# A change to a kernel

A Trainium2 kernel in raw Bass. Each change is traced through the code before it is run; then its result is given, and at the end why.

## The inputs

From the reference program:

~~~python
kernel_name = 'mk_lm_tower_d1_tok_ids768_r4_e3adf7'
~~~

The reference program's inputs, by name, type and shape:

~~~text
x: int32 [32, 128]
itok_BS_0_4999: int32 [32, 128]
mask_BS_i0_1: int32 [32, 128]
pos_BS: int32 [32, 128]
L0_tok_word_table: float32 [30522, 192]
L0_tok_domain_table: float32 [1250, 128]
L0_tok_pos_table: float32 [128, 192]
L0_tok_type_table: float32 [2, 192]
L0_tok_proj_w: float32 [192, 128]
L0_tok_proj_b: float32 [192]
L0_tok_ln_gamma: float32 [192]
L0_tok_ln_beta: float32 [192]
L0_attn_Wqr: float32 [192, 192]
L0_attn_Wqi: float32 [192, 192]
L0_attn_Wkr: float32 [192, 192]
L0_attn_Wki: float32 [192, 192]
L0_attn_Wv: float32 [192, 192]
L0_ffn_ln1_w: float32 [192]
L0_ffn_ln1_b: float32 [192]
L0_ffn_ln2_w: float32 [192]
L0_ffn_ln2_b: float32 [192]
L0_ffn_attn_qkv_w: float32 [192, 576]
L0_ffn_attn_qkv_b: float32 [576]
L0_ffn_attn_proj_w: float32 [192, 192]
L0_ffn_attn_proj_b: float32 [192]
L0_ffn_w_g: float32 [192, 8]
L0_ffn_exp_fc_w: float32 [8, 192, 768]
L0_ffn_exp_fc_b: float32 [8, 1, 768]
L0_ffn_exp_proj_w: float32 [8, 768, 192]
L0_ffn_exp_proj_b: float32 [8, 1, 192]
~~~

## The kernel

This version passes the check below. Parts that the changes do not touch are left out, as marked.

~~~python
from contextlib import ExitStack
import concourse.bass as bass
from concourse import mybir
F32 = mybir.dt.float32
F32R = mybir.dt.float32r
BF16 = mybir.dt.bfloat16
I32 = mybir.dt.int32
U32 = mybir.dt.uint32
ALU = mybir.AluOpType
ACT = mybir.ActivationFunctionType
AX = mybir.AxisListType
SEQS, SEQ, HID = 32, 128, 192
REST = HID - 128
TOKENS = SEQS * SEQ
HEADS, HEAD_DIM = 12, 16
GROUP = 4
GROUPS = SEQS // GROUP
BLOCKS = 3
JOBS = GROUP * BLOCKS
EXPERTS, TOPK, FF = 8, 2, 768
FF_CHUNKS = FF // 128
CAP = (TOPK * 5 * TOKENS) // (4 * EXPERTS)
CAP += CAP % 2
SLOTS = EXPERTS * CAP
CAP_TILES = CAP // 128
CHUNKS = [(0, 4), (4, 4), (8, 2)]
# ... lines 27 to 56 left out
class Phase:
# ... lines 58 to 65 left out
        self.pv_done = sem(f"{name}_pv_done")
# ... lines 67 to 70 left out
        self.step = {}
        self.sem, self.name = sem, name
    def named(self, what):
        if what not in self.step:
            self.step[what] = self.sem(f"{self.name}_{what}")
# ... lines 76 to 101 left out
def tower_kernel(nc, ids, kinds, word_table, domain_table, pos_table, kind_rows, domain_w, mag_qk, mag_v,
                 causal_qk, causal_qk_b, causal_v, ln_cols, rows, out_w, gate_w, fc_w, fc_b, pj_w, pj_b, out):
    ctx = ExitStack()
    with ctx:
        def sb(name, shape, dt=F32):
            return ctx.enter_context(nc.sbuf_tensor(name, shape, dt))
        def pb(name, shape):
# ... lines 109 to 116 stand in the diff
        resid = sb("resid", [128, SEQS, HID])
        xin = sb("xin", [128, SEQS, HID])
        logits = sb("logits", [128, SEQS, EXPERTS])
        ident = sb("ident", [128, 128])
        causal = sb("causal", [128, 128])
        zeros = sb("zeros", [128, HID])
# ... lines 123 to 125 left out
        w_hi = sb("w_hi", [128, 2, 3, 384], F32R)
        w_lo = sb("w_lo", [128, 2, 3, 384], F32R)
# ... lines 128 to 133 left out
        q_hi = sb("q_hi", [128, BLOCKS, GROUP, 128], F32R)
        q_lo = sb("q_lo", [128, BLOCKS, GROUP, 128], F32R)
        k_hi = sb("k_hi", [128, BLOCKS, GROUP, 2, 128], F32R)
        k_lo = sb("k_lo", [128, BLOCKS, GROUP, 2, 128], F32R)
# ... lines 138 to 140 left out
        vals = sb("vals", [128, GROUP, HEADS, 32])
# ... lines 142 to 151 left out
        work = sb("work", [128, 4096])
# ... lines 153 to 168 left out
        kind_hot = z_t[0:3, 1, :]
        gate_t = work[0:EXPERTS, 1536:2048]
        ctxn_t = work[:, 2048:2304].rearrange("p (c t) -> p c t", c=2)
        out_b = work[:, 2304:2304 + HID]
# ... lines 173 to 182 stand in the diff
        choice = sb("choice", [128, TOPK, SEQS])
        hot = scratch[:, 2, :].bitcast(BF16).rearrange("p (t e) -> p t e", e=EXPERTS)
        rank_e = work[:, 768:1280].rearrange("p (t e) -> p t e", e=EXPERTS)
# ... lines 186 to 193 stand in the diff
        mag = Phase(sem, "mag", front_fills_magnitude, back_turns, prep_fills_embedding, 2)
        cau = Phase(sem, "cau", front_fills_causal, back_fills_causal, prep_fills, 1)
        ring_full = [sem(f"ring_full{i}") for i in range(RING)]
        ring_free = [sem(f"ring_free{i}") for i in range(RING)]
        last = GROUPS - 1
# ... lines 199 to 216 left out
        zero_filled = sem("zero_filled")
# ... lines 218 to 224 left out
        z_kept = sem("z_kept")
        z_used = sem("z_used")
        raw = probs[:, :, :, :].rearrange("p j h k -> p (j h k)")
        def raw_weights(m):
# ... lines 229 to 235 stand in the diff
        hidden = raw.rearrange("p (u f t) -> p u f t", u=2, f=FF_CHUNKS)
# ... lines 237 to 252 stand in the diff
        fc_high = sem("fc_high")
        pj_loaded = [sem(f"pj_loaded{u}") for u in range(2)]
# ... lines 255 to 261 stand in the diff
        ex_high = sem("ex_high")
        FC_RING = 3
        fc_full = [sem(f"fc_full{i}") for i in range(FC_RING)]
        gelu_done = [sem(f"gelu_done{i}") for i in range(FC_RING)]
        y_full = [sem(f"y_full{i}") for i in range(2)]
        y_free = [sem(f"y_free{i}") for i in range(2)]
        y_stored = [sem(f"y_stored{i}") for i in range(OUT_RING)]
        rows_taken = [sem(f"rows_taken{i}") for i in range(TAKE_RING)]
# ... lines 270 to 275 stand in the diff
        @blk.sync
        def _(sp):
            n = 0
            def load(dst, src, done=const_loaded):
                sp.dma_start(dst, src).then_inc(done, 16)
# ... lines 281 to 292 left out
            for w_src, v_src, done, after in ((mag_qk, mag_v, mag_w_loaded, None),
# ... lines 294 to 296 left out
                if after is not None:
                    sp.wait_ge(mag.named("kinds_done"), GROUPS)
                load(raw_qk[:, 0, :, :], w_src[0:128, :, :], done)
                load(raw_qk[0:REST, 1, :, :], w_src[128:HID, :, :], done)
                load(raw_qk[REST:128, 1, :, :], w_src[128:HID, :, :], done)
                load(raw_v[:, 0, :], v_src[0:128, :], done)
                load(raw_v[0:REST, 1, :], v_src[128:HID, :], done)
# ... lines 304 to 318 stand in the diff
                    sp.wait_ge(raw_split, e + 1)
                    for dst, rows_ in ((raw_fc[:, 0, :], slice(0, 128)), (raw_fc[0:REST, 1, :], slice(128, HID)),
# ... lines 321 to 340 stand in the diff
            gp.memset(zeros[:, :], 0.0).then_inc(const_made, 1)
            gp.memset(half[:, :], -0.5)
            gp.memset(kind_hot[:, :], 1.0)
            gp.memset(ident[:, :], 0.0)
            gp.memset(causal[:, :], 0.0)
            gp.iota(kind_sc[:, 0:1], pattern=[[0, 1]], base=-1, channel_multiplier=2,
                    allow_small_or_imprecise_dtypes=True)
            gp.iota(kind_sc[:, 1:2], pattern=[[0, 1]], base=1, channel_multiplier=-1,
                    allow_small_or_imprecise_dtypes=True)
# ... lines 350 to 357 stand in the diff
                             pattern=[[-1, 128]], channel_multiplier=1)
            gp.affine_select(out=below[:, :], in_=below[:, :], compare_op=ALU.is_gt, fill=0.0, base=0,
                             pattern=[[1, 128]], channel_multiplier=-1)
            gp.affine_select(out=causal[:, :], in_=causal[:, :], compare_op=ALU.is_ge, fill=MASKED, base=0,
                             pattern=[[-1, 128]], channel_multiplier=1)
            gp.memset(vals[:, :, :, HEAD_DIM:HEAD_DIM + 1], 1.0).then_inc(ident_ready, 1)
            pool.wait_ge(const_loaded, CONST)
            def power(n, src, dst, eps, p, name, base):
                k = p.named(name + "_eps")
                gp.tensor_scalar(dst, src, eps, None, ALU.add).then_inc(k, 1)
                pool.wait_ge(k, n + 1)
                gp.tensor_tensor(dst, dst, half[:, 0:dst.shape[1]], ALU.pow).then_inc(p.named(name), 1)
            def gathers(g):
                pool.wait_ge(mag.named("emb_affine0"), g + 1)
                gp.tensor_copy(id_now[:, :, :], id_all[:, :, bass.ds(GROUP * g, GROUP)]).then_inc(id_copied, 1)
                pool.wait_ge(id_copied, g + 1)
                apart(pool)
                for table, dst, done, i in ((domain_table, got_dom, dom_got, 1), (word_table, got_word, word_got, 0),
                                            (pos_table, got_pos, pos_got, 2)):
                    for s in range(GROUP):
                        gp.indirect_dma_start(dst[:, s, :], None, table[:, :],
                                              bass.IndirectOffsetOnAxis(id_now[:, i, s:s + 1], 0)
                                              ).then_inc(done, 16)
            def embedding_norms(g):
# ... lines 382 to 385 left out
                apart(pool)
                power(g, moments[:, :, 1], rstd[:, 1, :], LN_EPS, mag, "x_rstd", 0)
            def negate_max_roots(g):
                for s in range(GROUP):
                    pool.wait_ge(mag.named("max_root_done"), GROUP * g + s + 1)
# ... lines 391 to 424 stand in the diff
                apart(pool)
                power(n, moments[:, :, 1], rstd[:, 0, :], LN_EPS, cau, "first_rstd", 0)
                k = cau.named("second_var")
                pool.wait_ge(cau.named("first_rstd"), n + 1)
                gp.tensor_tensor(rstd[:, 2, :], moments[:, :, 1], rstd[:, 0, :], ALU.mult).then_inc(k, 1)
                pool.wait_ge(k, 2 * n + 1)
                gp.tensor_tensor(rstd[:, 3, :], rstd[:, 2, :], rstd[:, 0, :], ALU.mult).then_inc(k, 1)
# ... lines 432 to 434 left out
            def negate_max(g):
                for s in range(GROUP):
                    pool.wait_ge(cau.scores_free, 2 * (JOBS * g + 3 * s + 3) + 2)
                    apart(pool)
                    gp.tensor_scalar(neg_max[:, s, :], row_max[:, s, :], -0.25, None,
                                     ALU.mult).then_inc(cau.neg_max_done, 1)
            def z_scale(g, s):
                n = GROUP * g + s
                pool.wait_ge(cau.named("z_moments"), n + 1)
                apart(pool)
                power(n, z_moments[:, 1:2], rstd[:, 4, 0:1], LN_EPS, cau, "z_rstd", 0)
            def keep_z(g, s):
                n = GROUP * g + s
                pool.wait_ge(z_ready, n + 1)
                gp.tensor_copy(xin[:, n, :], z[:, s % 2, :]).then_inc(z_kept, 1)
# ... lines 450 to 464 left out
            with pool.Fori(1, GROUPS - 1, 1) as g:
                one_pass(mag_loop, g)
            one_pass(mag_last, GROUPS - 1)
            one_pass(bridge, 0)
            with pool.Fori(1, GROUPS - 1, 1) as g:
# ... lines 470 to 478 stand in the diff
                pe.sem_inc(ring_free[i], 1)
            for p in (mag, cau):
                pe.sem_inc(p.scores_free, 2)
                pe.sem_inc(p.pv_done, 2)
                pe.sem_inc(p.ctx_copied, 1)
            def transpose(dst, src, n=128):
                return pe.transpose(dst, src, ident[0:n, 0:n])
            def split_product(dst, x, w_cols, v):
                pairs = ((x[0], w_cols[0]), (x[0], w_cols[1]), (x[1], w_cols[0]), (x[2], w_cols[2]),
# ... lines 488 to 496 left out
            def fill(p, g, f, place, d):
                i, n = place
                kind, s = f
# ... lines 500 to 507 left out
                elif kind == "proj":
# ... lines 509 to 511 left out
                    col = slice(128 * b, 128 * b + 128)
# ... lines 513 to 581 left out
            def values_product(p, gb, j, d):
# ... lines 583 to 591 left out
                last.then_inc(p.pv_done, 1)
# ... lines 593 to 603 left out
            pe.wait_ge(const_loaded, CONST)
# ... lines 605 to 612 left out
            with pe.Fori(1, GROUPS - 1, 1) as g:
                one_pass(cau_loop, g)
            one_pass(cau_last, GROUPS - 1)
            one_pass(tail, GROUPS)
            pe.wait_ge(hot_ready, 1)
# ... lines 618 to 623 stand in the diff
                pe.sem_inc(pj_used[i], 1)
            for i in range(FC_RING):
                pe.sem_inc(gelu_done[i], 1)
            for c in range(3):
# ... lines 628 to 634 stand in the diff
                    transpose(ps_x[i][:, 0:128], slot_x[c][:, t - t0, 0:128])
# ... lines 636 to 642 stand in the diff
                for t in (t0 + nt - 2, t0 + nt - 1):
                    pe.wait_ge(ex_turn_free[t % 2], e * (CAP_TILES // 2) + t // 2 + 2)
                tok = slice(0, 128 * nt)
                for f_ in range(FF_CHUNKS):
# ... lines 647 to 656 stand in the diff
                if c == 0:
                    pe.wait_ge(pj_loaded[u], 16 * r + 16)
                for i in range(FC_RING):
                    pe.wait_ge(gelu_done[i], e * 6 + 2 * c + 3)
                for t in range(t0, t0 + nt):
                    i, n = t % 2, e * (CAP_TILES // 2) + t // 2
                    pe.wait_ge(y_free[i], n + 1)
                    tok = slice(128 * (t - t0), 128 * (t - t0) + 128)
                    for f_ in range(FF_CHUNKS):
# ... lines 666 to 685 stand in the diff
            def split_weights_high(loaded, done, m):
                act.wait_ge(loaded, 6 * 16)
                raw_qk, raw_v = raw_weights(m)
                sc.activation(w_hi[:, :, 0:m, :], raw_qk, ACT.Copy).then_inc(done, 1)
                sc.activation(v_hi[:, :, :], raw_v, ACT.Copy).then_inc(done, 1)
            def fill(p, f, place, d):
                i, n = place
                kind, s = f
                src = ps_ring[:, i, :]
# ... lines 695 to 698 left out
                if kind == "xT":
                    two = slice(256 * s, 256 * s + 256)
                    by_chunk = src.rearrange("p (s c t) -> p c s t", s=2, c=2)
                    if p is mag:
                        sc.activation(x_hi[:, :, two].rearrange("p c (s t) -> p c s t", s=2), by_chunk,
                                      ACT.Copy).then_inc(p.high_done, 1)
# ... lines 705 to 713 left out
                elif kind == "proj":
# ... lines 715 to 719 left out
                    if p is mag:
                        sc.activation(dst, view, ACT.Copy).then_inc(p.high_done, 1)
# ... lines 722 to 766 left out
            def copy_ctx(p, gb, s):
                act.wait_ge(p.pv_done, JOBS * gb + 3 * s + 3 + 2)
                sc.activation(ctx_t[:, :, :], ps_ctx[:, 0:384].rearrange("p (b q) -> p b q", b=3),
                              ACT.Copy).then_inc(p.ctx_copied, 1)
# ... lines 771 to 795 left out
            act.wait_ge(const_loaded, CONST)
# ... lines 797 to 803 left out
            with act.Fori(1, GROUPS - 1, 1) as g:
                one_pass(cau_loop, g)
            one_pass(cau_last, GROUPS - 1)
# ... lines 807 to 817 stand in the diff
                    i, n = t % 2, e * (CAP_TILES // 2) + t // 2
                    act.wait_ge(ex_turn_full[i], n + 1)
                    if t > 0:
                        act.wait_ge(ex_turn_free[(t - 1) % 2], e * (CAP_TILES // 2) + (t - 1) // 2 + 2)
                    else:
                        act.wait_ge(ex_turn_free[1], e * (CAP_TILES // 2) + 1)
                    sc.activation(x_full[:, 0, 0:128], ps_x[i][:, 0:128], ACT.Identity, bias=ln_c[:, 6:7],
                                  scale=ln_c[:, 4:5])
                    sc.activation(x_full[:, 1, 0:128], ps_x[i][:, 128:256], ACT.Identity, bias=ln_c[:, 7:8],
                                  scale=ln_c[:, 5:6]).then_inc(ex_whole, 1)
            def gelus(e, c):
                nt = CHUNKS[c][1]
                for f_ in range(FF_CHUNKS):
                    i = f_ % FC_RING
                    act.wait_ge(fc_full[i], e * 6 + 2 * c + f_ // FC_RING + 1)
# ... lines 833 to 848 stand in the diff
            f = lambda a: a.bitcast(F32)
            def split_weights_low(loaded, high, done, m):
                dve.wait_ge(loaded, 6 * 16)
                dve.wait_ge(high, 2)
                raw_qk, raw_v = raw_weights(m)
                ve.tensor_tensor(w_lo[:, :, 0:m, :], raw_qk, f(w_hi[:, :, 0:m, :]),
                                 ALU.subtract).then_inc(done, 1)
                ve.tensor_tensor(v_lo[:, :, :], raw_v, f(v_hi[:, :, :]), ALU.subtract).then_inc(done, 1)
            def negate_imaginary_keys():
                for w in (w_hi, w_lo):
                    v = w[:, :, 2, :].rearrange("p c (h x) -> p c h x", x=32)[:, :, :, 0:HEAD_DIM]
                    ve.tensor_scalar(v, f(v), -1.0, None, ALU.mult).then_inc(mag_w_split, 1)
            def fill(p, g, fl, place):
                i, n = place
                kind, s = fl
                src = ps_ring[:, i, :]
# ... lines 865 to 867 left out
                if kind == "xT":
                    dve.wait_ge(p.high_done, high_count(p, g + 1 if kind == "xT" else g, fl))
                    if p is mag:
# ... lines 871 to 874 left out
                        ve.tensor_tensor(halves(x_hi[hl, 1, two]), by_chunk[hl, 1, :, :],
                                         halves(f(x_hi[hl, 1, two])), ALU.subtract).then_inc(free, 1)
                    else:
# ... lines 878 to 880 left out
                        ve.tensor_tensor(x_hi[hl, 1, two], x_full[hl, 1, :], f(x_hi[hl, 1, two]),
                                         ALU.subtract).then_inc(free, 1)
                elif kind == "proj":
                    dve.wait_ge(p.high_done, high_count(p, g + 1 if kind == "xT" else g, fl))
# ... lines 885 to 951 left out
            def high_count(p, g, fl):
                kind, s = fl
# ... lines 954 to 1005 left out
            def embedding_step(g, slot, places):
                tiles = resid[:, bass.ds(GROUP * g, GROUP), :]
# ... lines 1008 to 1022 left out
                elif slot in (16, 17):
                    i_row, op, src = ((0, ALU.mult, got_word[:, :, :]), (1, ALU.add, tiles))[slot - 16]
# ... lines 1025 to 1040 left out
            def causal_input_step(g, slot):
# ... lines 1042 to 1045 left out
                elif slot == 18:
# ... lines 1047 to 1054 left out
                    tiles = bass.ds(GROUP * g, GROUP)
                    ve.tensor_tensor(resid[:, tiles, :], resid[:, tiles, :], xin[:, tiles, :], ALU.add)
                elif slot == 20:
                    dve.wait_ge(cau.named("second_rstd"), g + 1)
                    for s in range(GROUP):
# ... lines 1060 to 1062 left out
                        ve.tensor_scalar(xn[:, s, 128:256].rearrange("p (c d) -> p c d", c=2),
                                         dup_view(xin[:, t, 128:HID]), r, None, ALU.mult).then_inc(cau.x_ready, 1)
# ... lines 1065 to 1081 left out
            def step(ins):
                count[0] += 1
                ins.then_inc(route, 1)
                dve.wait_ge(route, count[0])
            def route_tokens():
# ... lines 1087 to 1091 left out
                for t in range(SEQS):
                    last = ve.max_index(best_at[:, t, :], best[:, t, :], logits[:, t, :])
                step(last)
                ve.tensor_tensor(gap[:, 0, :], best[:, :, 1], best[:, :, 0], ALU.subtract).then_inc(gap_ready, 1)
# ... lines 1096 to 1102 stand in the diff
                dve.wait_ge(hot_ready, 1)
                total = ps_scores[:, 1, :].rearrange("p (t e) -> p t e", e=EXPERTS)
                for e in range(EXPERTS):
                    last = ve.tensor_tensor_scan(rank_e[:, :, e], one_f[:, :], total[:, :, e], 0.0,
# ... lines 1107 to 1112 left out
                ranks = rank[:, :, :].rearrange("p k t -> p (k t)")
                keeps = keep[:, :, :].rearrange("p k t -> p (k t)")
                step(ve.tensor_reduce(ranks, rank_e[:, :, :], AX.X, ALU.add))
                step(ve.tensor_scalar(keeps, ranks, float(CAP), None, ALU.is_lt))
                step(ve.tensor_scalar(slot_f[:, 0, :], keeps, -float(SLOTS), float(SLOTS), ALU.mult, ALU.add))
# ... lines 1118 to 1128 stand in the diff
                step(ve.tensor_tensor(weight[:, 1, :], gap[:, 1, :], weight[:, 0, :], ALU.mult))
# ... lines 1130 to 1141 stand in the diff
                    for t in range(t0, t0 + nt):
                        tok = slice(128 * (t - t0), 128 * (t - t0) + 128)
                        dve.wait_ge(ex_whole, e * CAP_TILES + t + 1)
                        ve.tensor_copy(x_hi[:, :, tok], x_full[:, :, 0:128]).then_inc(ex_high, 1)
                        dve.wait_ge(ex_high, e * CAP_TILES + t + 1)
                        ve.tensor_tensor(x_lo[:, tok], x_full[:, 0, 0:128], f(x_hi[:, 0, tok]), ALU.subtract)
                        ve.tensor_tensor(x_hi[hl, 1, tok], x_full[hl, 1, 0:128], f(x_hi[hl, 1, tok]),
                                         ALU.subtract).then_inc(ex_turn_free[t % 2], 1)
                def add_bias(e, c):
                    t0, nt = CHUNKS[c]
                    for t in range(t0, t0 + nt):
# ... lines 1153 to 1187 stand in the diff
            dve.sem_inc(z_kept, 2)
            dve.wait_ge(ident_ready, 1)
            dve.wait_ge(const_loaded, CONST)
            split_weights_low(mag_w_loaded, mag_w_high, mag_w_split, 3)
# ... lines 1192 to 1199 left out
            dve.wait_ge(mag.ctx_done, SEQS)
# ... lines 1201 to 1208 left out
def kernel(**inputs):
# ... lines 1210 to 1226 left out
    chunks = lambda a: np.stack([a[0:128], np.concatenate([a[128:], a[128:]])], axis=1)
# ... lines 1228 to 1258 left out
~~~

## The check

Each version is built for the chip and then run in the instruction-level simulator with its race detector on. The run must end, and the outputs must be finite and agree with the reference within bounds. A version can fail by a data race, a semaphore race, a deadlock, NaN or inf, wrong values, a read of memory that it has not written, or a refusal by the build. The simulator fills memory that was never written with NaN and refuses most reads of bytes that still belong to an earlier tile. The race detector takes semaphore waits and drains, with what follows from them, as order. Queue order serves between TensorE's matmuls and transposes, except in the row-tile case below; on another engine it does not order a compute instruction's write after an earlier compute instruction's read, whatever the distance. It also counts as data races, when nothing orders them, two engines on one PSUM bank and 32-partition quadrant, reads included; two matmuls from different row tiles of one tiling mode into one bank and quadrant; and two Pool instructions in which different Q7 cores both read or both write the same 16 partitions, the cores being counted from each operand's start partition. A wait on an engine's compute instruction covers its earlier compute instructions. Most reads of SBUF or PSUM bytes last written under another tensor's name are refused, padding included.

## Change 1, to the kernel above

~~~diff
--- before.py
+++ after.py
@@ -109,8 +109,8 @@
             return ctx.enter_context(nc.psum_tensor(name, shape, F32))
         def sem(name):
             return ctx.enter_context(nc.semaphore(name))
-        slot_in = nc.dram_tensor("slot_in", [SLOTS, HID], F32, kind="Internal").ap()
-        slot_out = nc.dram_tensor("slot_out", [SLOTS, HID], F32, kind="Internal").ap()
+        token_in = nc.dram_tensor("token_in", [TOKENS, 256], F32, kind="Internal").ap()
+        token_out = nc.dram_tensor("token_out", [TOPK * TOKENS, HID], F32, kind="Internal").ap()
         ps_scores = pb("ps_scores", [128, 4, 512])
         ps_ctx = pb("ps_ctx", [128, 512])
         ps_ring = pb("ps_ring", [128, RING, 512])
@@ -173,10 +173,11 @@
         x_full = sb("x_full", [128, 2, 256])
         z_stats = sb("z_stats", [128, 6])
         z_moments = sb("z_moments", [128, 2])
-        number_e = sb("number_e", [128, EXPERTS])
+        number = work[:, 3840:3968]
         below = sb("below", [128, 128], BF16)
         ones_b = sb("ones_b", [128, 128], BF16)
         one_f = sb("one_f", [128, TOPK * SEQS])
+        token_no = work[:, 1472:1536]
         scratch = work[:, 0:1536].rearrange("p (a n) -> p a n", n=256)
         best = scratch[:, 0, :].rearrange("p (t e) -> p t e", e=8)
         best_at = scratch[:, 1, :].bitcast(U32).rearrange("p (t e) -> p t e", e=8)
@@ -186,8 +187,18 @@
         rank = sb("rank", [128, TOPK, SEQS])
         keep = sb("keep", [128, TOPK, SEQS])
         slot_f = work[:, 1280:1472].rearrange("p (a n) -> p a n", a=3)
-        put_at = sb("put_at", [128, TOPK * SEQS], I32)
-        take_at = sb("take_at", [128, TOPK * SEQS], I32)
+        at_i = scratch[:, 0, :].bitcast(I32).rearrange("p (a n) -> p a n", a=4)
+        at_f = scratch[:, 1, :].rearrange("p (a n) -> p a n", a=4)
+        LOW, HIGH = 128, SLOTS // 128
+        PAIRS_AT_ONCE, HOT_RING = 4, 3
+        low_hot = q_hi[:, :, :, :].rearrange("p b s k -> p (b s k)").rearrange(
+            "p (r c n) -> p r c n", r=HOT_RING, c=PAIRS_AT_ONCE)
+        high_hot = q_lo[:, :, :, :].rearrange("p b s k -> p (b s k)")[:, 0:HOT_RING * PAIRS_AT_ONCE * HIGH].rearrange(
+            "p (r c n) -> p r c n", r=HOT_RING, c=PAIRS_AT_ONCE)
+        slots_now = sb("slots_now", [128, 2, 2, CAP_TILES], I32)
+        of_slot = scratch[:, 2, 0:240].rearrange("p (a n) -> p a n", a=3)
+        slot_src = sb("slot_src", [128, HIGH], I32)
+        slot_dst = sb("slot_dst", [128, HIGH], I32)
         weight = sb("weight", [128, TOPK, SEQS])
         gap = sb("gap", [128, 3, SEQS])
         fc_bias = sb("fc_bias", [128, EXPERTS, FF_CHUNKS])
@@ -229,7 +240,9 @@
             place, n = (raw, 3 * 768) if m == 3 else (work, 2 * 768)
             return (place[:, 0:n].rearrange("p (c m n) -> p c m n", c=2, m=m),
                     place[:, n:n + 2 * HID].rearrange("p (c n) -> p c n", c=2))
-        raw_fc = work[:, 0:2 * FF].rearrange("p (c n) -> p c n", c=2)
+        raw_fc = vals[:, :, :, :].rearrange("p s h d -> p (s h d)").rearrange("p (c n) -> p c n", c=2)
+        fc_hi = k_hi[:, :, :, :, :].rearrange("p b s m k -> p (b s m k)").rearrange("p (u c n) -> p u c n", u=2, c=2)
+        fc_lo = k_lo[:, :, :, :, :].rearrange("p b s m k -> p (b s m k)").rearrange("p (u c n) -> p u c n", u=2, c=2)
         pj_w_sb = work[:, 2 * FF:2 * FF + 2 * FF_CHUNKS * HID].rearrange("p (u c n) -> p u c n", u=2, c=FF_CHUNKS)
         pj_bias = got[:, 0:EXPERTS * HID].rearrange("p (e n) -> p e n", e=EXPERTS)
         slot_x = [square[:, i, :, :, :].rearrange("p h m k -> p h (m k)") for i in range(2)] + [xn[:, 0:2, :]]
@@ -237,16 +250,22 @@
         OUT_RING = 5
         slot_y = z_t[:, :, :].rearrange("p c t -> p (c t)")[:, 0:OUT_RING * HID].rearrange(
             "p (t d) -> p t d", t=OUT_RING)
-        TAKE_RING = 16
-        taken = raw.rearrange("p (r k d) -> p r k d", r=TAKE_RING, k=TOPK)
+        TAKE_TILES, TAKE_RING = 4, 4
+        taken = raw.rearrange("p (r k t d) -> p r k t d", r=TAKE_RING, k=TOPK, t=TAKE_TILES)
         ps_x = [ps_ring[:, 2, :], ps_ctx[:, :]]
         route = sem("route")
         hot_ready = sem("hot_ready")
         ranked = sem("ranked")
         gap_ready = sem("gap_ready")
         gap_exp = sem("gap_exp")
-        put_ready = sem("put_ready")
-        slots_put = sem("slots_put")
+        hots_made = sem("hots_made")
+        hots_used = sem("hots_used")
+        mapped = sem("mapped")
+        map_ready = sem("map_ready")
+        rows_stored = sem("rows_stored")
+        number_made = sem("number_made")
+        src_copied = sem("src_copied")
+        dst_copied = sem("dst_copied")
         bias_loaded = sem("bias_loaded")
         raw_loaded = sem("raw_loaded")
         raw_split = sem("raw_split")
@@ -255,7 +274,6 @@
         pj_used = [sem(f"pj_used{u}") for u in range(2)]
         x_loaded = [sem(f"x_loaded{c}") for c in range(3)]
         x_turned = [sem(f"x_turned{c}") for c in range(3)]
-        fc_used = sem("fc_used")
         ex_turn_full = [sem(f"ex_turn_full{i}") for i in range(2)]
         ex_turn_free = [sem(f"ex_turn_free{i}") for i in range(2)]
         ex_whole = sem("ex_whole")
@@ -270,6 +288,8 @@
         first_added = sem("first_added")
         token_done = sem("token_done")
         out_stored = sem("out_stored")
+        CONST = 14 * 16
+        ZERO_FILLS = TOPK * TOKENS // 1024
         blk = ctx.enter_context(nc.Block())
         def apart(eng):
             eng.sem_inc(wait_ended, 1)
@@ -304,15 +324,21 @@
                 load(raw_v[REST:128, 1, :], v_src[128:HID, :], done)
                 if after is None:
                     sp.wait_ge(const_made, 1)
-                    for t in range(SLOTS // 1280):
-                        sp.dma_start(slot_in[1280 * t:1280 * (t + 1), :].rearrange("(k p) d -> p k d", p=128),
-                                     zeros[:, :].unsqueeze(1).to_broadcast([128, 10, HID])
+                    for t in range(ZERO_FILLS):
+                        sp.dma_start(token_out[1024 * t:1024 * (t + 1), :].rearrange("(k p) d -> p k d", p=128),
+                                     zeros[:, :].unsqueeze(1).to_broadcast([128, 8, HID])
                                      ).then_inc(zero_filled, 16)
             sp.dma_start(fc_bias[:, :, :], fc_b).then_inc(bias_loaded, 16)
             sp.wait_ge(mag.named("emb_affine0"), GROUPS + 1)
             for e in range(EXPERTS):
                 sp.dma_start(pj_bias[:, e, :], pj_b[e:e + 1, :].to_broadcast([128, HID])).then_inc(bias_loaded, 16)
-            sp.wait_ge(slots_put, 16 * TOPK * SEQS)
+            with sp.Fori(0, GROUPS, 1) as g:
+                sp.wait_ge(z_kept, GROUP * g + GROUP + 2)
+                rows_ = token_in[bass.ds(GROUP * 128 * g, GROUP * 128), :].rearrange("(t p) d -> p t d", p=128)
+                tiles = xin[:, bass.ds(GROUP * g, GROUP), :]
+                sp.dma_start(rows_[:, :, 0:HID], tiles).then_inc(rows_stored, 16)
+                sp.dma_start(rows_[:, :, HID:256], tiles[:, :, 128:HID]).then_inc(rows_stored, 16)
+            sp.wait_ge(cau.pv_done, JOBS * GROUPS + 2)
             with sp.Fori(0, EXPERTS // 2, 1) as r:
                 for u in range(2):
                     e = r * 2 + u
@@ -321,20 +347,20 @@
                                        (raw_fc[REST:128, 1, :], slice(128, HID))):
                         sp.dma_start(dst, fc_w[bass.ds(e, 1), rows_, :].rearrange("e p n -> p (e n)")
                                      ).then_inc(raw_loaded, 16)
+                    sp.wait_ge(hot_ready, 1)
                     sp.wait_ge(pj_used[u], r + 1)
                     sp.dma_start(pj_w_sb[:, u, :, :], pj_w[bass.ds(e, 1), :, :].rearrange(
                         "e (c p) n -> p (e c) n", p=128)).then_inc(pj_loaded[u], 16)
-                    for c, (t0, nt) in enumerate(CHUNKS):
-                        sp.wait_ge(x_turned[c], e + 1)
-                        src = slot_in[bass.ds(e * CAP + t0 * 128, nt * 128), :].rearrange("(t p) d -> p t d", p=128)
-                        sp.dma_start(slot_x[c][:, :, 0:HID], src).then_inc(x_loaded[c], 16)
-                        sp.dma_start(slot_x[c][:, :, HID:256], src[:, :, 128:HID]).then_inc(x_loaded[c], 16)
-            for t in range(0, SEQS, 4):
-                sp.wait_ge(token_done, t + 4)
-                sp.dma_start(out[t:t + 4].rearrange("t p d -> p t d"), resid[:, t:t + 4, :]).then_inc(out_stored, 16)
-            sp.wait_ge(out_stored, 16 * (SEQS // 4))
-            sp.wait_ge(zero_filled, 16 * (SLOTS // 1280))
-        CONST = 14 * 16
+            for i in range(OUT_RING):
+                sp.wait_ge(y_stored[i], 16 * EXPERTS * CAP_TILES // OUT_RING)
+            for q in range(SEQS // TAKE_TILES):
+                o = q % TAKE_RING
+                if q >= TAKE_RING:
+                    sp.wait_ge(token_done, TAKE_TILES * (q - TAKE_RING + 1))
+                for k in range(TOPK):
+                    row = k * TOKENS + 128 * TAKE_TILES * q
+                    sp.dma_start(taken[:, o, k, :, :], token_out[row:row + 128 * TAKE_TILES, :].rearrange(
+                        "(t p) d -> p t d", p=128)).then_inc(rows_taken[o], 16)
         @blk.gpsimd
         def _(pool):
             gp = nc.gpsimd
@@ -350,8 +376,6 @@
             gp.memset(below[:, :], 1.0)
             gp.memset(ones_b[:, :], 1.0)
             gp.memset(one_f[:, :], 1.0)
-            gp.iota(number_e[:, :], pattern=[[1, EXPERTS]], base=0, channel_multiplier=0,
-                    allow_small_or_imprecise_dtypes=True)
             gp.memset(vals[:, :, :, :], 0.0).then_inc(const_made, 1)
             pool.wait_ge(const_made, 2)
             gp.affine_select(out=ident[:, :], in_=ident[:, :], compare_op=ALU.not_equal, fill=1.0, base=0,
@@ -391,34 +415,45 @@
                     apart(pool)
                     gp.tensor_scalar(neg_max[:, s, :], row_root[:, s, :], -1.0, None,
                                      ALU.mult).then_inc(mag.neg_max_done, 1)
-            def put_tokens():
-                pool.wait_ge(put_ready, 1)
-                pool.wait_ge(zero_filled, 16 * (SLOTS // 1280))
-                pool.wait_ge(z_kept, SEQS + 2)
-                for k in range(TOPK):
-                    for t in range(SEQS):
-                        c = k * SEQS + t
-                        gp.indirect_dma_start(slot_in[:, :], bass.IndirectOffsetOnAxis(put_at[:, c:c + 1], 0),
-                                              xin[:, t, :], None, bounds_check=SLOTS - 1, oob_is_err=False
-                                              ).then_inc(slots_put, 16)
-            def store_slots():
-                with pool.Fori(0, EXPERTS, 1) as e:
+            def take_row(u, t):
+                c, (t0, nt) = next((c, at) for c, at in enumerate(CHUNKS) if at[0] <= t < sum(at))
+                gp.indirect_dma_start(slot_x[c][:, t - t0, :], None, token_in[:, :],
+                                      bass.IndirectOffsetOnAxis(slots_now[:, u, 0, t:t + 1], 0)
+                                      ).then_inc(x_loaded[c], 16)
+            def put_row(e, u, t):
+                pool.wait_ge(y_free[t % 2], e * (CAP_TILES // 2) + t // 2 + 2)
+                apart(pool)
+                gp.indirect_dma_start(token_out[:, :], bass.IndirectOffsetOnAxis(slots_now[:, u, 1, t:t + 1], 0),
+                                      slot_y[:, t % OUT_RING, :], None, bounds_check=TOPK * TOKENS - 1,
+                                      oob_is_err=False).then_inc(y_stored[t % OUT_RING], 16)
+            def slots_at_hand(a, table, e, u, done):
+                gp.tensor_copy(slots_now[:, u, a, :], table[:, bass.ds(e * CAP_TILES, CAP_TILES)]).then_inc(done, 1)
+                pool.wait_ge(done, e + 1)
+                apart(pool)
+            def move_rows():
+                pool.wait_ge(map_ready, 2)
+                slots_at_hand(0, slot_src, 0, 0, src_copied)
+                pool.wait_ge(rows_stored, 2 * 16 * GROUPS)
+                for t in range(CAP_TILES):
+                    take_row(0, t)
+                pool.wait_ge(zero_filled, 16 * ZERO_FILLS)
+                def expert(e, u, more):
+                    if more:
+                        slots_at_hand(0, slot_src, e + 1, 1 - u, src_copied)
+                    slots_at_hand(1, slot_dst, e, u, dst_copied)
                     for t in range(CAP_TILES):
-                        i = t % 2
-                        pool.wait_ge(y_free[i], e * (CAP_TILES // 2) + t // 2 + 2)
-                        gp.dma_start(slot_out[bass.ds(e * CAP + 128 * t, 128), :], slot_y[:, t % OUT_RING, :]
-                                     ).then_inc(y_stored[t % OUT_RING], 16)
-            def take_rows():
-                for i in range(OUT_RING):
-                    pool.wait_ge(y_stored[i], 16 * EXPERTS * CAP_TILES // OUT_RING)
-                for t in range(SEQS):
-                    if t >= TAKE_RING:
-                        pool.wait_ge(token_done, t - TAKE_RING + 1)
-                    for k in range(TOPK):
-                        c = k * SEQS + t
-                        gp.indirect_dma_start(taken[:, t % TAKE_RING, k, :], None, slot_out[:, :],
-                                              bass.IndirectOffsetOnAxis(take_at[:, c:c + 1], 0)
-                                              ).then_inc(rows_taken[t % TAKE_RING], 16)
+                        for c, (t0, nt) in enumerate(CHUNKS):
+                            if more and t == t0:
+                                pool.wait_ge(x_turned[c], e + 2)
+                                apart(pool)
+                        if more:
+                            take_row(1 - u, t)
+                        put_row(e, u, t)
+                with pool.Fori(0, EXPERTS // 2 - 1, 1) as r:
+                    expert(r * 2, 0, True)
+                    expert(r * 2 + 1, 1, True)
+                expert(EXPERTS - 2, 0, True)
+                expert(EXPERTS - 1, 1, False)
             def layer_norm_scales(g):
                 n = g
                 pool.wait_ge(cau.named("moments"), n + 1)
@@ -470,9 +505,11 @@
                 one_pass(cau_loop, g)
             one_pass(cau_last, GROUPS - 1)
             one_pass(tail, GROUPS)
-            put_tokens()
-            store_slots()
-            take_rows()
+            gp.iota(number, pattern=[[1, 128]], base=0, channel_multiplier=0,
+                    allow_small_or_imprecise_dtypes=True)
+            gp.iota(token_no, pattern=[[0, TOPK], [128, SEQS]], base=1, channel_multiplier=1,
+                    allow_small_or_imprecise_dtypes=True).then_inc(number_made, 1)
+            move_rows()
         @blk.tensor
         def _(pe):
             for i in range(RING):
@@ -618,6 +655,15 @@
             hots = hot[:, :, :].rearrange("p t e -> p (t e)")
             pe.matmul(ps_scores[:, 0, :], below[:, :], hots, start=True, stop=True)
             pe.matmul(ps_scores[:, 1, :], ones_b[:, :], hots, start=True, stop=True).then_inc(ranked, 1)
+            chunks = TOPK * SEQS // PAIRS_AT_ONCE
+            for q in range(chunks):
+                pe.wait_ge(hots_made, q + 1)
+                k, at = divmod(q, chunks // TOPK)
+                for j in range(PAIRS_AT_ONCE):
+                    last = pe.matmul(ps_scores[:, 2 + k, 0:HIGH], low_hot[:, q % HOT_RING, j, :],
+                                     high_hot[:, q % HOT_RING, j, :], start=(at == 0 and j == 0),
+                                     stop=(at == chunks // TOPK - 1 and j == PAIRS_AT_ONCE - 1))
+                last.then_inc(hots_used, 1)
             for i in range(2):
                 pe.sem_inc(ex_turn_free[i], 1)
                 pe.sem_inc(y_free[i], 1)
@@ -628,7 +674,7 @@
                 pe.sem_inc(x_turned[c], 1)
             def turn_x(e, c):
                 t0, nt = CHUNKS[c]
-                pe.wait_ge(x_loaded[c], 32 * e + 32)
+                pe.wait_ge(x_loaded[c], e * (16 * nt) + 16 * nt)
                 for t in range(t0, t0 + nt):
                     i, n = t % 2, e * (CAP_TILES // 2) + t // 2
                     pe.wait_ge(ex_turn_free[i], n + 1)
@@ -636,7 +682,7 @@
                     transpose(ps_x[i][:, 128:256], slot_x[c][:, t - t0, 128:256]).then_inc(ex_turn_full[i], 1)
                 pe.transpose(ps_scores[0:32, 3, 0:128], slot_x[c][:, nt - 1, 0:32], ident[:, :]
                              ).then_inc(x_turned[c], 1)
-            def first_layer(e, c):
+            def first_layer(u, e, c):
                 t0, nt = CHUNKS[c]
                 if c == 0:
                     pe.wait_ge(raw_split, e + 2)
@@ -647,10 +693,9 @@
                     i = f_ % FC_RING
                     pe.wait_ge(gelu_done[i], e * 6 + 2 * c + f_ // FC_RING + 1)
                     col = slice(128 * f_, 128 * f_ + 128)
-                    wh = w_hi[:, :, :, :].rearrange("p c m n -> p c (m n)")
-                    wl = w_lo[:, :, :, :].rearrange("p c m n -> p c (m n)")
                     split_product(ps_scores[:, i, tok], (x_hi[:, 0, tok], x_lo[:, tok], x_hi[:, 1, tok]),
-                                  (wh[:, 0, col], wl[:, 0, col], wh[:, 1, col], wl[:, 1, col]), False
+                                  (fc_hi[:, u, 0, col], fc_lo[:, u, 0, col], fc_hi[:, u, 1, col],
+                                   fc_lo[:, u, 1, col]), False
                                   ).then_inc(fc_full[i], 1)
             def second_layer(r, u, e, c):
                 t0, nt = CHUNKS[c]
@@ -666,20 +711,25 @@
                         last = pe.matmul(ps_ring[:, i, 0:HID], hidden[:, c % 2, f_, tok], pj_w_sb[:, u, f_, :],
                                          start=(f_ == 0), stop=(f_ == FF_CHUNKS - 1))
                     last.then_inc(y_full[i], 1)
-            with pe.Fori(0, EXPERTS // 2, 1) as r:
-                for u in range(2):
-                    e = r * 2 + u
-                    turn_x(e, 0)
-                    first_layer(e, 0)
-                    turn_x(e, 1)
-                    second_layer(r, u, e, 0)
-                    first_layer(e, 1)
-                    turn_x(e, 2)
-                    second_layer(r, u, e, 1)
-                    first_layer(e, 2)
-                    pe.transpose(ps_scores[0:32, 3, 0:128], ident[:, 0:32], ident[:, :]).then_inc(fc_used, 1)
-                    second_layer(r, u, e, 2)
-                    pe.transpose(ps_scores[0:32, 3, 0:128], ident[:, 0:32], ident[:, :]).then_inc(pj_used[u], 1)
+            def expert(r, u, more):
+                e = r * 2 + u
+                first_layer(u, e, 0)
+                turn_x(e, 1)
+                second_layer(r, u, e, 0)
+                first_layer(u, e, 1)
+                turn_x(e, 2)
+                second_layer(r, u, e, 1)
+                first_layer(u, e, 2)
+                if more:
+                    turn_x(e + 1, 0)
+                second_layer(r, u, e, 2)
+                pe.transpose(ps_scores[0:32, 3, 0:128], ident[:, 0:32], ident[:, :]).then_inc(pj_used[u], 1)
+            turn_x(0, 0)
+            with pe.Fori(0, EXPERTS // 2 - 1, 1) as r:
+                expert(r, 0, True)
+                expert(r, 1, True)
+            expert(EXPERTS // 2 - 1, 0, True)
+            expert(EXPERTS // 2 - 1, 1, False)
         @blk.scalar
         def _(act):
             sc = nc.scalar
@@ -807,11 +857,10 @@
             one_pass(tail, GROUPS)
             act.wait_ge(gap_ready, 1)
             sc.activation(gap[:, 1, :], gap[:, 0, :], ACT.Exp).then_inc(gap_exp, 1)
-            def expert_weights_high(e):
+            def expert_weights_high(e, u):
                 act.wait_ge(raw_loaded, 48 * e + 48)
-                act.wait_ge(fc_used, e + 1)
-                sc.activation(w_hi[:, :, 0:2, :], raw_fc.rearrange("p c (m n) -> p c m n", m=2),
-                              ACT.Copy).then_inc(fc_high, 1)
+                apart(act)
+                sc.activation(fc_hi[:, u, :, :], raw_fc, ACT.Copy).then_inc(fc_high, 1)
             def whole_x(e, c):
                 t0, nt = CHUNKS[c]
                 for t in range(t0, t0 + nt):
@@ -833,16 +882,28 @@
                     apart(act)
                     sc.activation(hidden[:, c % 2, f_, 0:128 * nt], ps_scores[:, i, 0:128 * nt], ACT.Gelu,
                                   bias=fc_bias[:, e, f_:f_ + 1]).then_inc(gelu_done[i], 1)
-            act.sem_inc(fc_used, 1)
-            act.wait_ge(bias_loaded, 16 * (1 + EXPERTS))
-            with act.Fori(0, EXPERTS, 1) as e:
-                expert_weights_high(e)
-                whole_x(e, 0)
+            def expert(e, u, more):
                 gelus(e, 0)
                 whole_x(e, 1)
+                if more:
+                    expert_weights_high(e + 1, 1 - u)
                 gelus(e, 1)
                 whole_x(e, 2)
                 gelus(e, 2)
+                if more:
+                    whole_x(e + 1, 0)
+            act.wait_ge(bias_loaded, 16 * (1 + EXPERTS))
+            expert_weights_high(0, 0)
+            whole_x(0, 0)
+            with act.Fori(0, EXPERTS // 2 - 1, 1) as r:
+                expert(r * 2, 0, True)
+                expert(r * 2 + 1, 1, True)
+            expert(EXPERTS - 2, 0, True)
+            expert(EXPERTS - 1, 1, False)
+            for t in range(0, SEQS, 4):
+                act.wait_ge(token_done, t + 4)
+                act.dma_start(out[t:t + 4].rearrange("t p d -> p t d"), resid[:, t:t + 4, :]).then_inc(out_stored, 16)
+            act.wait_ge(out_stored, 16 * (SEQS // 4))
         @blk.vector
         def _(dve):
             ve = nc.vector
@@ -1096,7 +1157,8 @@
                 step(ve.tensor_copy(choice[:, :, :], best_at[:, :, 0:TOPK].rearrange("p t k -> p k t")))
                 chosen = choice[:, :, :].rearrange("p k t -> p (k t)")
                 pairs = TOPK * SEQS
-                ve.tensor_tensor(hot[:, :, :], number_e[:, :].unsqueeze(1).to_broadcast([128, pairs, EXPERTS]),
+                dve.wait_ge(number_made, 1)
+                ve.tensor_tensor(hot[:, :, :], number[:, 0:EXPERTS].unsqueeze(1).to_broadcast([128, pairs, EXPERTS]),
                                  chosen.unsqueeze(2).to_broadcast([128, pairs, EXPERTS]),
                                  ALU.is_equal).then_inc(hot_ready, 1)
                 dve.wait_ge(ranked, 1)
@@ -1118,11 +1180,34 @@
                 step(ve.tensor_tensor(slot_f[:, 0, :], slot_f[:, 0, :], ranks, ALU.add))
                 step(ve.scalar_tensor_tensor(out=slot_f[:, 0, :], in0=chosen, scalar=float(CAP),
                                              in1=slot_f[:, 0, :], op0=ALU.mult, op1=ALU.add))
-                ve.tensor_copy(put_at[:, :], slot_f[:, 0, :]).then_inc(put_ready, 1)
-                step(ve.tensor_scalar(slot_f[:, 1, :], ranks, float(CAP - 1), None, ALU.min))
-                step(ve.scalar_tensor_tensor(out=slot_f[:, 2, :], in0=chosen, scalar=float(CAP),
-                                             in1=slot_f[:, 1, :], op0=ALU.mult, op1=ALU.add))
-                ve.tensor_copy(take_at[:, :], slot_f[:, 2, :]).then_inc(put_ready, 1)
+                low_i, high_i, low, high = at_i[:, 0, :], at_i[:, 1, :], at_f[:, 0, :], at_f[:, 1, :]
+                step(ve.tensor_copy(at_i[:, 2, :], slot_f[:, 0, :]))
+                step(ve.tensor_scalar(low_i, at_i[:, 2, :], LOW - 1, None, ALU.bitwise_and))
+                step(ve.tensor_scalar(high_i, at_i[:, 2, :], LOW.bit_length() - 1, None, ALU.logical_shift_right))
+                step(ve.tensor_copy(low, low_i))
+                step(ve.tensor_copy(high, high_i))
+                for q in range(pairs // PAIRS_AT_ONCE):
+                    if q >= HOT_RING:
+                        dve.wait_ge(hots_used, q - HOT_RING + 1)
+                    some = slice(PAIRS_AT_ONCE * q, PAIRS_AT_ONCE * (q + 1))
+                    ve.tensor_tensor(low_hot[:, q % HOT_RING, :, :],
+                                     number.unsqueeze(1).to_broadcast([128, PAIRS_AT_ONCE, LOW]),
+                                     low[:, some].unsqueeze(2).to_broadcast([128, PAIRS_AT_ONCE, LOW]), ALU.is_equal)
+                    for j in range(PAIRS_AT_ONCE):
+                        c = PAIRS_AT_ONCE * q + j
+                        last = ve.tensor_scalar(high_hot[:, q % HOT_RING, j, :], number[:, 0:HIGH], high[:, c:c + 1],
+                                                token_no[:, c:c + 1], ALU.is_equal, ALU.mult)
+                    last.then_inc(hots_made, 1)
+                dve.wait_ge(hots_used, pairs // PAIRS_AT_ONCE)
+                second, token, empty = (of_slot[:, i, :] for i in range(3))
+                step(ve.tensor_copy(second, ps_scores[:, 3, 0:HIGH]))
+                step(ve.tensor_tensor(token, second, ps_scores[:, 2, 0:HIGH], ALU.add))
+                ve.tensor_scalar(slot_src[:, :], token, -1.0, 0.0, ALU.add, ALU.max).then_inc(map_ready, 1)
+                step(ve.tensor_scalar(second, second, 0.0, float(TOKENS), ALU.is_gt, ALU.mult))
+                step(ve.tensor_scalar(empty, token, 0.0, float(4 * TOKENS), ALU.is_equal, ALU.mult))
+                step(ve.tensor_tensor(token, token, second, ALU.add))
+                step(ve.tensor_tensor(token, token, empty, ALU.add))
+                ve.tensor_scalar(slot_dst[:, :], token, -1.0, None, ALU.add).then_inc(map_ready, 1)
                 dve.wait_ge(gap_exp, 1)
                 step(ve.tensor_scalar(gap[:, 2, :], gap[:, 1, :], 1.0, None, ALU.add))
                 step(ve.reciprocal(weight[:, 0, :], gap[:, 2, :]))
@@ -1130,12 +1215,11 @@
                 step(ve.tensor_tensor(weight[:, :, :], weight[:, :, :], keep[:, :, :], ALU.mult))
             def experts():
                 dve.wait_ge(bias_loaded, 16 * (1 + EXPERTS))
-                dve.sem_inc(raw_split, 1)
-                def split_weights(e):
+                def split_weights(e, u):
                     dve.wait_ge(raw_loaded, 48 * e + 48)
                     dve.wait_ge(fc_high, e + 1)
-                    ve.tensor_tensor(w_lo[:, :, 0:2, :], raw_fc.rearrange("p c (m n) -> p c m n", m=2),
-                                     f(w_hi[:, :, 0:2, :]), ALU.subtract).then_inc(raw_split, 1)
+                    ve.tensor_tensor(fc_lo[:, u, :, :], raw_fc, f(fc_hi[:, u, :, :]), ALU.subtract
+                                     ).then_inc(raw_split, 1)
                 def split_x(e, c):
                     t0, nt = CHUNKS[c]
                     hl = slice(REST, 128)
@@ -1153,35 +1237,45 @@
                         i, n = t % 2, e * (CAP_TILES // 2) + t // 2
                         dve.wait_ge(y_full[i], n + 1)
                         o = t % OUT_RING
-                        if not (isinstance(e, int) and t < OUT_RING):
+                        if not (isinstance(e, int) and e == 0 and t < OUT_RING):
                             dve.wait_ge(y_stored[o], e * (16 * CAP_TILES // OUT_RING) + 16 * (t // OUT_RING))
                         ve.tensor_tensor(slot_y[:, o, :], ps_ring[:, i, 0:HID], pj_bias[:, e, :], ALU.add
                                          ).then_inc(y_free[i], 1)
-                def expert(e):
-                    split_weights(e)
-                    split_x(e, 0)
+                def expert(e, u, more):
                     split_x(e, 1)
+                    if more:
+                        split_weights(e + 1, 1 - u)
                     add_bias(e, 0)
                     split_x(e, 2)
                     add_bias(e, 1)
+                    if more:
+                        split_x(e + 1, 0)
                     add_bias(e, 2)
-                expert(0)
-                with dve.Fori(1, EXPERTS, 1) as e:
-                    expert(e)
+                split_weights(0, 0)
+                split_x(0, 0)
+                expert(0, 0, True)
+                expert(1, 1, True)
+                with dve.Fori(1, EXPERTS // 2 - 1, 1) as r:
+                    expert(r * 2, 0, True)
+                    expert(r * 2 + 1, 1, True)
+                expert(EXPERTS - 2, 0, True)
+                expert(EXPERTS - 1, 1, False)
             def combine():
                 for t in range(SEQS + 1):
                     if t < SEQS:
-                        o = t % TAKE_RING
-                        dve.wait_ge(rows_taken[o], 16 * TOPK * (t // TAKE_RING + 1))
-                        ve.scalar_tensor_tensor(out=resid[:, t, :], in0=taken[:, o, 0, :],
+                        q, at = divmod(t, TAKE_TILES)
+                        dve.wait_ge(rows_taken[q % TAKE_RING], 16 * TOPK * (q // TAKE_RING + 1))
+                        ve.scalar_tensor_tensor(out=resid[:, t, :], in0=taken[:, q % TAKE_RING, 0, at, :],
                                                 scalar=weight[:, 0, t:t + 1], in1=resid[:, t, :],
                                                 op0=ALU.mult, op1=ALU.add).then_inc(first_added, 1)
                     if t > 0:
                         b = t - 1
+                        q, at = divmod(b, TAKE_TILES)
                         dve.wait_ge(first_added, b + 1)
-                        ve.scalar_tensor_tensor(out=resid[:, b, :], in0=taken[:, b % TAKE_RING, 1, :],
+                        ve.scalar_tensor_tensor(out=resid[:, b, :], in0=taken[:, q % TAKE_RING, 1, at, :],
                                                 scalar=weight[:, 1, b:b + 1], in1=resid[:, b, :],
                                                 op0=ALU.mult, op1=ALU.add).then_inc(token_done, 1)
+            dve.sem_inc(raw_split, 1)
             dve.sem_inc(mag.max_done, 2)
             dve.sem_inc(mag.named("emb_affine0"), 1)
             dve.sem_inc(z_used, 2)
~~~

### Trace

1. Hunks in order.
- DRAM: `slot_in`/`slot_out` become `token_in` [4096,256] and `token_out` [8192,192].
- `number` and `token_no` move into `work`; `at_i`, `at_f`, `of_slot` sit in `scratch`; `low_hot`/`high_hot` in `q_hi`/`q_lo`; `slots_now`, `slot_src`, `slot_dst` are new.
- `raw_fc` moves to `vals`, `fc_hi`/`fc_lo` to `k_hi`/`k_lo` with two halves; `taken` becomes 4 slots of 4 tiles.
- New semaphores; `fc_used` goes.
- SP: 8 zero fills, `token_in` stores, weight loads, `taken` loads.
- Pool: indirect takes and puts per expert, two iotas.
- PE: 16 chunks of hot matmuls into banks 2 and 3; `turn_x(e + 1, 0)` moves ahead.
- ACT: weights one expert ahead; stores `out`.
- DVE: slot map, reordered experts, combine by four tiles.

2. Sizes. CAP = 2*5*4096/32 = 1280, SLOTS = 10240, HIGH = 80, CAP_TILES = 10. `vals` has 4*12*32 = 1536 columns = 2*768. `k_hi` has 3*4*2*128 = 3072 = 2*2*768. `q_hi` has 1536 = 3*4*128; `high_hot` uses 960. `taken` 4*2*4*192 = 6144 = 2*6*512, the size of `hidden`. In `work`: `pj_w_sb` is 1536:3840, `number` 3840:3968, `slot_f` 1280:1472, `token_no` 1472:1536, `rank_e` 768:1280, `of_slot` 512:752. Only the overlap of `of_slot` with `hot` is live nearby, and `dve.wait_ge(ranked, 1)` puts PE's reads of `hot` before it. SBUF growth is about 256 bytes per partition.

3. Does the map give the right slots? A pair has slot = 128*high + low; the matmul sums `low_hot[p, low] * high_hot[p, high]`, so cell [low, high] holds token+1. `slot_src[:, 10e+t]` is then slot 1280e+128t+p. A dropped pair has slot >= 10240, high >= 80, and matches no column. Chunks 0..7 are k=0 into bank 2, 8..15 are k=1 into bank 3, each with start on its first matmul only. Token numbers reach 4096, at most 12 significant bits; the Trainium skill does not give F32R's width, and keeping k in separate banks holds the numbers that small. An empty slot gives dst 16383, above the bound 8191, and src max(-1,0) = 0. A k=1 slot gives 4096+token. The arithmetic holds.

4. Hot ring. q=3 waits `hots_used` 1, q=15 waits 13; chunk q-3 is read before reuse. First writes over `q_hi` follow `ranked`, a PE instruction after all score matmuls. `at_i` overwrites `best`: the gap subtraction that reads it precedes `step(choice)`, whose wait covers it. `token` is rewritten after `slot_src` reads it: the intervening `step` on `second` waits on a later DVE instruction and covers that read, so the write-after-read closes.

5. PSUM. DVE reads bank 3 for `second` and bank 2 for `token` while PE may go on. PE's next write to bank 3 is in `turn_x(0, 0)`, after `x_loaded[0]` 64; those takes follow `map_ready` 2, which DVE signals after both reads.

6. `number` and `token_no` come from two Pool iotas after the tail; DVE waits `number_made` 1 before `hot`. A wait on the second covers the first. Earlier uses of columns 3840:3968 are in lines left out, and no printed line conflicts. `token_no` has a two-level pattern of 2*32 = 64 elements for a 64-column output; whether the builder wants equal dimensions is not printed.

7. Stores of `token_in`. SP waits `z_kept` 4g+6: 6 at g=0, 34 at g=7, equal to 2+32. Columns 0:192 and 192:256 are both written in all rows. Pool waits 2*16*8 = 256, the full total, before any take.

8. Weights. SP waits `pv_done` 12*8+2 = 98, the same count as the final `copy_ctx`, so `vals`, `k_hi`, `k_lo` are free. `raw_fc` e waits `raw_split` e+1, with the initial 1 now at DVE's start; DVE's split follows `fc_high`, so both readers are done. Does ACT overwrite `fc_hi[1-u]` while PE reads expert e-1? `expert_weights_high(e + 1, 1 - u)` follows `gelus(e, 0)`, whose `fc_full` comes from PE after e-1. That closes it, and DVE inherits the order through `fc_high`. `pj_w_sb` waits `hot_ready`, after logits have consumed `gate_t`.

9. Takes. Expert 0's ten are issued first. `x_loaded[0]` reaches 64 per expert and `x_loaded[2]` 32; PE waits e*16*nt+16*nt, always the total in flight. Takes for e+1 wait `x_turned[c]` e+2 = init 1 plus e+1 turns. Offset table: at e=1 Pool rewrites `slots_now[:, 0, 0]`, read by expert 0's takes; during e=0 Pool waited `x_turned` 2 for every c, and PE had waited for those loads.

10. Puts. At e=2 `slots_now[:, 0, 1]` is rewritten; expert 0's puts read it. In e=1 DVE's `add_bias` for t=0..4 waits `y_stored[o]` 32, all of expert 0's puts, and Pool waited that expert's `y_free`. The guard is now `e == 0 and t < OUT_RING`, so static e=1,6,7 wait correctly. For t=5 the wait is 32e+16. Puts follow `zero_filled` 128, ordering the two writers of `token_out`; rows in one put are distinct.

11. Could the new order lock? PE e: FL0, turn1, SL0, FL1, turn2, SL1, FL2, turn(e+1,0), SL2. ACT: gelu0, whole1, weights e+1, gelu1, whole2, gelu2, whole(e+1,0). DVE: x1, weights e+1, bias0, x2, bias1, x(e+1,0), bias2. PE's turn(e+1,0) needs takes 0..3 of e+1, which Pool issues with only puts 0..2 before, i.e. SL0. Its four turns need ACT after gelu2 (FL2 issued) and DVE after bias1 (SL1 issued). Take 8 waits turn(e,2) and put 7, from SL1. SP's weights e+1 need only `raw_split` e+2 and `pj_used` of expert e-2. DVE's bias at t=5 needs put 0, already possible. No cycle. Last expert: e=7 takes nothing.

12. Are `x_hi` and `hidden` safe? DVE's x1 needs turn1, issued after FL0; x(e+1,0) needs the turn after FL2. gelu0 of e+1 into half 0 waits FL0 of e+1, after SL2 of e.

13. Combine. SP waits all `y_stored` at 16*8*10/5 = 256, so `raw` and `token_out` are ready. q=4 waits `token_done` 4, q=7 waits 16; DVE waits 32*(q//4+1). ACT stores `out` on `token_done` and waits 128. SP's removed end waits are covered by these.

14. Forecast: no fault found. Riskiest is the reuse of `slots_now` under indirect DMAs, closed by `x_turned` at e+2 and by `y_stored` through `y_free`. What remains is the iota pattern and the unseen users of `work`; a pass is expected.

Verdict before the run: it passes the check (chance of passing: 77 in 100).

### Result

The version passed the check.

## Why change 1 passed

A near version failed with a data race:

~~~text
RaceCondition: Single-core race (core 0)
WRITE(slots_now) without proper synchronization with prior op READ(slots_now) that updates y_stored0 to 32, but this WRITE only waited on y_stored0 >= 16.
Prior Instruction I-807 :  PL DMACopy out=[dt.float32@token_out_set:[[192, 8192], [1, 192]]] in=[dt.float32@z_t_set:[[1024, 128], [1, 192]], dt.int32@slots_now_set+15:[[40, 128], [1, 1]], R[Pool_val_8191_805]] queue=qPoolDynamic mode=Copy oob_is_err=False cce_op=AluOpType.bypass single_packet=False ant_dge_precooked=False  update:S[y_stored0]+=16
[cut]
~~~

From that version to this one:

~~~diff
--- before.py
+++ after.py
@@ -265,5 +265,6 @@
         rows_stored = sem("rows_stored")
         number_made = sem("number_made")
-        slots_copied = sem("slots_copied")
+        src_copied = sem("src_copied")
+        dst_copied = sem("dst_copied")
         bias_loaded = sem("bias_loaded")
         raw_loaded = sem("raw_loaded")
@@ -426,13 +427,11 @@
                                       slot_y[:, t % OUT_RING, :], None, bounds_check=TOPK * TOKENS - 1,
                                       oob_is_err=False).then_inc(y_stored[t % OUT_RING], 16)
-            def slots_at_hand(e, u):
-                tiles = bass.ds(e * CAP_TILES, CAP_TILES)
-                gp.tensor_copy(slots_now[:, u, 0, :], slot_src[:, tiles]).then_inc(slots_copied, 1)
-                gp.tensor_copy(slots_now[:, u, 1, :], slot_dst[:, tiles]).then_inc(slots_copied, 1)
-                pool.wait_ge(slots_copied, e * 2 + 2)
+            def slots_at_hand(a, table, e, u, done):
+                gp.tensor_copy(slots_now[:, u, a, :], table[:, bass.ds(e * CAP_TILES, CAP_TILES)]).then_inc(done, 1)
+                pool.wait_ge(done, e + 1)
                 apart(pool)
             def move_rows():
                 pool.wait_ge(map_ready, 2)
-                slots_at_hand(0, 0)
+                slots_at_hand(0, slot_src, 0, 0, src_copied)
                 pool.wait_ge(rows_stored, 2 * 16 * GROUPS)
                 for t in range(CAP_TILES):
@@ -441,5 +440,6 @@
                 def expert(e, u, more):
                     if more:
-                        slots_at_hand(e + 1, 1 - u)
+                        slots_at_hand(0, slot_src, e + 1, 1 - u, src_copied)
+                    slots_at_hand(1, slot_dst, e, u, dst_copied)
                     for t in range(CAP_TILES):
                         for c, (t0, nt) in enumerate(CHUNKS):
@@ -1238,5 +1238,5 @@
                         dve.wait_ge(y_full[i], n + 1)
                         o = t % OUT_RING
-                        if not (isinstance(e, int) and t < OUT_RING):
+                        if not (isinstance(e, int) and e == 0 and t < OUT_RING):
                             dve.wait_ge(y_stored[o], e * (16 * CAP_TILES // OUT_RING) + 16 * (t // OUT_RING))
                         ve.tensor_tensor(slot_y[:, o, :], ps_ring[:, i, 0:HID], pj_bias[:, e, :], ALU.add
~~~

The easiest place to break is the reuse of the destination offsets in `slots_now`, which puts read while in flight. In the near version, `slots_at_hand(e + 1, 1 - u)` wrote both tables one expert ahead. At e=1 it rewrote the half that expert 0's puts read.

The message fits: `slots_now_set+15` is u=0, a=1, t=5, whose put raises `y_stored0` to 32. Pool knew only of 16, the wait of `add_bias` for t=5 of expert 0, inherited through `y_free`. The message states the rule: the write must be ordered after the completion of the DMA that reads the offsets.

Here `slots_at_hand(1, slot_dst, e, u, dst_copied)` writes expert e's destinations at the start of e, so at e=2 it replaces expert 0's. By then `put_row` of expert 1 has waited `y_free`. DVE's `dve.wait_ge(y_stored[o], ...)` asked for 32 at t=0..4 and 48 at t=5..9, which covers all of expert 0's puts.

The source half may still run one expert ahead, because `pool.wait_ge(x_turned[c], e + 2)` shows that the takes landed.

The guard `e == 0` is a separate matter. It keeps the static experts 1, 6 and 7 from overwriting `slot_y` for t=0..4 under earlier puts. That fault was not run alone.

On a chip. No chip run of this version is shown, and a pass in the simulator leaves that open.

The trace in hindsight. The forecast was right. Step 10 decided it, with step 9 for the source half, and its 32 matches the near version's message.

Step 11 is false in "`pj_used` of expert e-2": loading expert e+1 waits for expert e-1. Expert 2 waits `pj_used[0]` at 2, the initial 1 plus expert 0. Its "need only" also omits `hot_ready`. There is still no cycle.

Step 2 is false in "Only the overlap of `of_slot` with `hot` is live nearby": `at_i` also lies over `best`, as step 4 itself treats.

The pass settles, for the build and the simulator, the iota pattern, the F32R doubt and the unseen users of `work`. Step 6 and the `gate_t` remark in step 8 rested on left-out lines.

To carry over. When offset tables for indirect DMAs are double-buffered, find for each table the wait that proves the last DMA reading that half has completed. The take table and the put table can need different moments of rewriting.
